# A change to a kernel

A Trainium2 kernel in raw Bass. Each change is traced through the code before it is run; then its result is given, and at the end why.

## The inputs

From the reference program:

~~~python
kernel_name = 'mk_recurrent_d4_jaxref_r8_efa8a8'
~~~

The reference program's inputs, by name, type and shape:

~~~text
L0_attn_x: float32 [2, 512, 256]
L0_attn_w_qkv: float32 [256, 6144]
L0_attn_w_o: float32 [2048, 256]
L0_ffn_gate_w: float32 [256, 8]
L0_ffn_w1: float32 [8, 256, 1024]
L0_ffn_b1: float32 [8, 1024]
L0_ffn_w2: float32 [8, 1024, 256]
L0_ffn_b2: float32 [8, 256]
L0_ffn_wd: float32 [8, 256, 32]
L0_ffn_wu: float32 [8, 32, 256]
L0_ffn_sw1: float32 [256, 1024]
L0_ffn_sb1: float32 [1024]
L0_ffn_sw2: float32 [1024, 256]
L0_ffn_sb2: float32 [256]
L0_ffn_swd: float32 [256, 32]
L0_ffn_swu: float32 [32, 256]
L1_attn_time_first: float32 [256]
L1_attn_time_mix_k: float32 [1, 1, 256]
L1_attn_time_mix_v: float32 [1, 1, 256]
L1_attn_time_mix_r: float32 [1, 1, 256]
L1_attn_xx: float32 [1, 1, 256]
L1_attn_aa: float32 [1, 1, 256]
L1_attn_bb: float32 [1, 1, 256]
L1_attn_pp: float32 [1, 1, 256]
L1_attn_w_key: float32 [256, 256]
L1_attn_w_value: float32 [256, 256]
L1_attn_w_rec: float32 [256, 256]
L1_attn_w_out: float32 [256, 256]
L1_ffn_weight: float32 [256, 256]
L1_ffn_scale_weight: float32 [256]
L1_ffn_bias: float32 [256]
L2_attn_w_qkv: float32 [256, 768]
L2_attn_w_dense: float32 [256, 256]
L2_ffn_Wg: float32 [8, 256, 256]
L2_ffn_Wu: float32 [8, 256, 256]
L2_ffn_Wd: float32 [8, 256, 256]
L2_ffn_Wr: float32 [256, 8]
L2_ffn_temperature: float32 [1]
L3_attn_wq: float32 [256, 256]
L3_attn_wk: float32 [256, 256]
L3_attn_wv: float32 [256, 256]
L3_attn_wo: float32 [256, 256]
L3_attn_lq1: float32 [32]
L3_attn_lk1: float32 [32]
L3_attn_lq2: float32 [32]
L3_attn_lk2: float32 [32]
L3_ffn_W1: float32 [1024, 256]
L3_ffn_W2: float32 [256, 1024]
L3_ffn_W3: float32 [1024, 256]
~~~

## The kernel

This version passes the check below. Parts that the changes do not touch are left out, as marked.

~~~python
from contextlib import ExitStack
import numpy as np
import concourse.bass as bass
from concourse import mybir
F32 = mybir.dt.float32
I32 = mybir.dt.int32
F32R = mybir.dt.float32r
ALU = mybir.AluOpType
ACT = mybir.ActivationFunctionType
AX = mybir.AxisListType
P = 128
B, S, D = 2, 512, 256
T = B * S
NT = T // P
DC = D // P
# ... lines 16 to 18 left out
NE, CAP, FF, RANK = 8, 160, 1024, 32
NF = FF // P
SLOTS = 2 * CAP
SROWS = [128, 128, SLOTS - 256]
# ... lines 23 to 36 left out
C_END = 1090
def constants():
    c = np.zeros((P, C_END), np.float32)
# ... lines 40 to 56 left out
def rounded(v):
    return bass.AP(tensor=TWIN[v.tensor.name], offset=v.offset, ap=v.ap)
def r(v):
    return rounded(v).bitcast(F32R)
# ... lines 61 to 66 left out
        self.eng, self.sem, self.n = eng, sem, 0
# ... lines 68 to 71 left out
def build(nc, a, out, layers=4):
    ctx = ExitStack()
    with ctx:
        def sem(name):
            return ctx.enter_context(nc.semaphore(name))
# ... lines 77 to 88 left out
        con = sb("con", [P, C_END])
# ... lines 90 to 96 left out
        ident = con[:, C_ID:C_ID + P]
        arenaB = twinned("arenaB", [P, 16384])
# ... lines 99 to 104 left out
        vals = part(arenaB, 0, NH * T, r="p (h t) -> p h t", h=NH)
        wqkv = [part(arenaC, 768 * q, 768, r="p (c w) -> p c w", c=DC) for q in range(2)]
# ... lines 107 to 110 left out
        acc = [part(arenaC, 11776 + S * b, S) for b in range(B)]
        xlo = s_tok[:, :, :].rearrange("p a d -> p (a d)").rearrange("p (c t) -> p c t", c=DC)
        wqkv_hi = [part(arenaD, 768 * q, 768, r="p (c w) -> p c w", c=DC) for q in range(2)]
        qlo = [part(arenaD, 1536 + 1024 * q, T) for q in range(2)]
        klo = [part(arenaD, 3584 + 1024 * q, T) for q in range(2)]
        acc_hi = [part(arenaD, 5632 + S * b, S) for b in range(B)]
# ... lines 117 to 130 left out
        hE = part(arenaC, 1280, NF * SLOTS, r="p (f n) -> p f n", f=NF)
        aE = arenaC[0:RANK, 3840:3840 + SLOTS]
        yE = [part(arenaC, 7168 + 768 * q, 768, r="p (s d) -> p s d", s=3) for q in range(2)]
        wexp_hi = [part(arenaC, 8704, 4096), part(arenaB, 0, 4096)]
# ... lines 135 to 137 left out
        hE_hi = part(arenaB, 4096, NF * SLOTS, r="p (f n) -> p f n", f=NF)
        xeT_lo = [part(arenaB, 6656 + 640 * q, 640, r="p (c n) -> p c n", c=DC) for q in range(2)]
        hS = part(arenaB, 0, NF * T, r="p (f t) -> p f t", f=NF)
        sw = part(arenaB, 8192, DC * FF + NF * D + DC * RANK + NF + D)
# ... lines 142 to 147 left out
        swu = arenaB[0:RANK, 12616:12616 + D]
        aS = arenaB[0:RANK, 12872:12872 + T]
        got = [part(arenaC, 8704 + NT * D * k, NT * D, r="p (t d) -> p t d", t=NT) for k in range(2)]
        gate = part(small, 0, DC * NE, r="p (c e) -> p c e", c=DC)
        gate_hi = part(small, 1440, DC * NE, r="p (c e) -> p c e", c=DC)
        lgT = arenaC[0:NE, 0:T]
# ... lines 154 to 157 left out
        before = part(small, 336, 128, r="p (t k e) -> p t k e", t=NT, k=2)
# ... lines 159 to 173 left out
        w_rwkv = part(arenaB, 13896, 4 * DC * D, r="p (i c o) -> p i c o", i=4, c=DC)
# ... lines 175 to 178 left out
        mixed = part(arenaB, 0, 3 * DC * T, r="p (i c t) -> p i c t", i=3, c=DC)
        kk, vv, rr = (part(arenaB, 6144 + 2048 * i, DC * T, r="p (c t) -> p c t", c=DC) for i in range(3))
# ... lines 181 to 185 left out
        qkv2 = part(arenaB, 0, NT * 768, r="p (t n) -> p t n", t=NT)
        rot = part(arenaB, 6144, 1024, r="p (t h e) -> p t h e", t=4, h=H2)
        prod = part(arenaB, 7168, 1024, r="p (t h e) -> p t h e", t=4, h=H2)
        ctx_tok = part(arenaB, 8192, NT * D, r="p (t n) -> p t n", t=NT)
        ctxT = part(arenaB, 10240, DC * T, r="p (c t) -> p c t", c=DC)
        tree = part(arenaB, 12288, 1024)
        sc2 = part(arenaB, 13312, 256, r="p (s u m) -> p s u m", s=2, u=2)
        mx2 = part(arenaB, 13568, 128, r="p (s m) -> p s m", s=2)
        wexp2 = [part(arenaD, 1536 * q, 1536, r="p (i c n) -> p i c n", i=3, c=DC) for q in range(2)]
        w_qkv2_hi = part(arenaC, 10752, DC * (768 + E2), r="p (c n) -> p c n", c=DC)
        wexp2_hi = [m.rearrange("p (i c n) -> p i c n", i=3, c=DC)
                    for m in (arenaB[:, 13696:15232], xn[:, 0:6, :].rearrange("p t d -> p (t d)"))]
# ... lines 198 to 205 left out
        w_qkv3_hi = part(arenaB, 0, DC * 768, r="p (c n) -> p c n", c=DC)
        w_gate3_hi = part(arenaB, 1536, DC * FF, r="p (c n) -> p c n", c=DC)
        w_up3_hi = part(arenaB, 3584, DC * FF, r="p (c n) -> p c n", c=DC)
# ... lines 209 to 220 left out
        kz = [s_tok[:, :, :].rearrange("p a d -> p (a d)").rearrange("p (c t) -> p c t", c=DC),
              part(arenaB, 5632, DC * T, r="p (c t) -> p c t", c=DC)]
        hid3 = part(arenaB, 8192, NF * T, r="p (f t) -> p f t", f=NF)
        sq3 = part(arenaD, 0, 1024, r="p (q n) -> p q n", q=2)
        step3 = part(small, 820, 256)
        rms = sb("rms", [P, NT, 32])
        rmsr = sb("rmsr", [P, NT, 32])
        lam_in = sb("lam_in", [P, 4, 32])
        lam = part(small, 1420, 8)
        put_at = sb("put_at", [P, NT, 2], I32)
        get_at = sb("get_at", [P, NT, 2], I32)
# ... lines 232 to 238 stand in the diff
        xe_in = [sem(f"xe_in{q}") for q in range(2)]
        sw_in, x_out = sem("sw_in"), sem("x_out")
        slots_zero, slots_put, rows_got = sem("slots_zero"), sem("slots_put"), sem("rows_got")
        rows_out = [sem(f"rows_out{q}") for q in range(2)]
        dve_link, pool_link = sem("dve_link"), sem("pool_link")
        filled = sem("filled")
        HALVES, ONES, ZEROS = 1, 2, 3
        ln_var, ln_rstd, xn_done = sem("ln_var"), sem("ln_rstd"), sem("xn_done")
        turn_ready, xnT_act, xnT_dve = sem("turn_ready"), sem("xnT_act"), sem("xnT_dve")
# ... lines 248 to 253 left out
        wqkv_rounded, wqkv_split = sem("wqkv_rounded"), sem("wqkv_split")
# ... lines 255 to 266 left out
        wlin_done, g_ready, vec_in = sem("wlin_done"), sem("g_ready"), sem("vec_in")
# ... lines 268 to 290 left out
        XLO = [xlo, None, xlo, xlo3]
        XT_ACT = [4 * n for n in range(5)]
        XT_DVE = [4 * sum(SPLIT[:n]) for n in range(5)]
        def quarter(v, i):
            return v[:, :, i * 256:(i + 1) * 256].rearrange("p c (t n) -> p t c n", t=2)
        HID_BANKS = 4
        def y_bank(s):
            return bank[6 + s // 2][0:SROWS[s], s % 2 * D:(s % 2 + 1) * D]
        def turned_bank(i):
            return bank[i][:, :].rearrange("p (t c n) -> p t c n", t=2, c=DC)
# ... lines 301 to 315 stand in the diff
            sp.dma_start(wo, a["wo"].rearrange("p (h d) -> p h d", h=NH)).then_inc(wo_in, 16)
            def load_first(e, q):
                sp.dma_start(wexp[q][:, 0:W_2], a["wexp"][e][:, 0:W_2] if isinstance(e, int) else
                             a["wexp"][bass.ds(e, 1), :, 0:W_2].rearrange("e p n -> (e p) n")).then_inc(w1exp_in[q], 16)
            def load_second(e, q):
                sp.dma_start(wexp[q][:, W_2:WPACK], a["wexp"][e][:, W_2:WPACK] if isinstance(e, int) else
                             a["wexp"][bass.ds(e, 1), :, W_2:WPACK].rearrange("e p n -> (e p) n")).then_inc(w2exp0_in[q], 16)
                sp.dma_start(wu[q], a["wu"][e]).then_inc(w2exp0_in[q], 16)
                sp.dma_start(b2[q], a["b2"][e].to_broadcast([P, D])).then_inc(w2exp0_in[q], 16)
            with sp.Fori(1, NH // 2) as pair:
                for q in range(2):
                    sp.wait_ge(proj_ready, 12 * pair + 6 * q - 6)
                    sp.dma_start(wqkv[q], a["wqkv"][bass.ds(2 * pair + q, 1)].rearrange("h p (c w) -> (h p) c w", c=DC)
                                 ).then_inc(wqkv_in[q], 16)
            def load_slots(e, q):
                r = a_slots(e)
                sp.dma_start(xe[q][:, 0:2, :], r[0:256, :].rearrange("(s p) d -> p s d", p=P)).then_inc(xe_in[q], 16)
                sp.dma_start(xe[q][0:SROWS[2], 2, :], r[256:SLOTS, :]).then_inc(xe_in[q], 16)
            def a_slots(e):
                if isinstance(e, int):
                    return slots_d[e * SLOTS:(e + 1) * SLOTS, :]
                return slots_d.rearrange("(e r) d -> e r d", e=NE)[bass.ds(e, 1)].rearrange("e r d -> (e r) d")
# ... lines 338 to 348 left out
            rows_e = rows_d.rearrange("(e r) d -> e r d", e=NE)
            def store_rows(e, q):
# ... lines 351 to 353 left out
                sp.dma_start(r[256:SLOTS, :], yE[q][0:SROWS[2], 2, :]).then_inc(rows_out[q], 16)
            with sp.Fori(0, NE // 2 - 1) as pair:
# ... lines 356 to 362 left out
            for q in range(2):
                store_rows(NE - 2 + q, q)
# ... lines 365 to 395 left out
                sp.wait_ge(e2_ready, 8 * E2 - 16)
                down_in(E2 - 1, 1)
                sp.wait_ge(e2_ready, 8 * E2)
                sp.dma_start(part(arenaD, 3072, 2048), a["wff3"][:, 0:2048]).then_inc(wgate3_in, 16)
                sp.dma_start(part(arenaD, 1536, DC * D), a["w3"][:, 1536:2048]).then_inc(wout3_in, 16)
            for i in range(NT // 2):
                sp.wait_ge(x_done, (layers - 1) * NT // 2 + i + 1)
                sp.dma_start(out[256 * i:256 * i + 256, :].rearrange("(n p) d -> p n d", p=P), x[:, 2 * i:2 * i + 2, :]).then_inc(x_out, 16)
            sp.wait_ge(x_out, 16 * NT // 2)
        @block.gpsimd
# ... lines 406 to 417 stand in the diff
            def rotary_attention():
                def heads(s0, which):
                    return qkv2[:, 4 * s0:4 * s0 + 4, which * D:(which + 1) * D]
                def table(at, half=None):
                    v = con[:, at:at + D]
                    if half is None:
                        return v.unsqueeze(1).to_broadcast([P, 4, D])
                    return v.rearrange("p (h two i) -> p h two i", h=H2, two=2)[:, :, half, :].unsqueeze(1).to_broadcast([P, 4, H2, 8])
                def halves(v, half):
                    return v.rearrange("p t (h two i) -> p t h two i", h=H2, two=2)[:, :, :, half, :]
# ... lines 428 to 442 left out
                            sc2[:, s0, u0, :].unsqueeze(2)
                        link(pool.tensor_tensor(dst, src[:, :, 0:w], src[:, :, w:2 * w], ALU.add))
                        src = dst
                pool.tensor_scalar(sc2, sc2, HD2 ** -0.5, None, ALU.mult).then_inc(sc_done, 1)
                pool.wait_ge(prob2_done, 2)
                for s0 in range(2):
                    for u0 in range(2):
                        w = sc2[:, s0, u0, :].rearrange("p (t h) -> p t h", h=H2).unsqueeze(3).to_broadcast([P, 4, H2, HD2])
                        v = heads(u0, 2).rearrange("p t (h e) -> p t h e", h=H2)
                        link(pool.tensor_tensor(rot if u0 == 0 else prod, v, w, ALU.mult))
# ... lines 453 to 459 stand in the diff
                                   ).then_inc(wqkv_rounded, 1)
                pool.wait_ge(wqkv_rounded, h + 1)
                pool.tensor_tensor(r(wqkv[q]), wqkv[q], rounded(wqkv_hi[q]), ALU.subtract).then_inc(wqkv_split, 1)
            def rest_k(h, q, b):
                sl = slice(b * S, (b + 1) * S)
                pool.wait_ge(kfull_done, 2 * h + b + 1)
                pool.tensor_tensor(r(klo[q][:, sl]), klo[q][:, sl], rounded(kT[q][:, sl]), ALU.subtract).then_inc(klo_done, 1)
            def split_sums(h, b):
                pool.wait_ge(acc_done, ACC0 + 8 * h + 4 * b + 4)
                pool.tensor_tensor(r(acc_hi[b]), acc[b], ones[:, 0:1].to_broadcast([P, S]), ALU.mult).then_inc(acc_rounded, 1)
                pool.wait_ge(acc_rounded, 2 * h + b + 1)
                pool.tensor_tensor(r(acc[b]), acc[b], rounded(acc_hi[b]), ALU.subtract).then_inc(acc_split, 1)
            def head(h, q, turn, first=False):
                if not first:
                    split_sums(h - 1, 1)
                split_qkv(h + 2, q, turn)
                rest_k(h + 1, 1 - q, 0)
# ... lines 477 to 483 stand in the diff
            head(0, 0, 1, first=True)
            with pool.Fori(0, NH // 2 - 2) as pair:
                head(2 * pair + 1, 1, pair + 1)
                head(2 * pair + 2, 0, pair + 2)
            head(NH - 3, 1, NH // 2 - 1)
            split_sums(NH - 3, 1)
            rest_k(NH - 1, 1, 0)
            split_sums(NH - 2, 0)
            rest_k(NH - 1, 1, 1)
# ... lines 493 to 495 left out
            for t in range(NT):
                for k in range(2):
                    pool.indirect_dma_start(out=slots_d, out_offset=bass.IndirectOffsetOnAxis(put_at[:, t, k:k + 1], 0),
                                            in_=xn[:, t, :], in_offset=None, bounds_check=NE * SLOTS - 1,
                                            oob_is_err=False).then_inc(slots_put, 16)
            def split_expert(e, w, hi, wd_hi_):
                for n, (v, h) in ((4, (w[:, 0:W_D], hi[:, 0:W_D])), (5, (w[:, W_D:W_B], wd_hi_)),
                                  (7, (w[:, W_2:W_2 + 1024], hi[:, -2048:-1024])), (9, (w[:, W_2 + 1024:WPACK], hi[:, -1024:]))):
                    pool.wait_ge(w_rounded, 9 * e + n)
                    pool.tensor_tensor(r(v), v, rounded(h), ALU.subtract).then_inc(w_split, 1)
            wd_flat = [v.rearrange("p c r -> p (c r)") for v in wd_hi]
            split_expert(0, wexp[0], wexp_hi[0], wd_flat[0])
            with pool.Fori(0, NE // 2 - 1) as pair:
                split_expert(2 * pair + 1, wexp[1], wexp_hi[1], wd_flat[1])
                split_expert(2 * pair + 2, wexp[0], wexp_hi[0], wd_flat[0])
            split_expert(NE - 1, wexp[1], wexp_hi[1], wd_flat[1])
            split_expert(NE, sw, sw_hi, sw_hi[:, W_D:W_B])
            for q in range(2):
                pool.wait_ge(rows_out[q], ROWS0 + 32 * NE // 2)
            for t in range(NT):
                for k in range(2):
                    pool.indirect_dma_start(out=got[k][:, t, :], out_offset=None, in_=rows_d,
                                            in_offset=bass.IndirectOffsetOnAxis(get_at[:, t, k:k + 1], 0),
                                            bounds_check=NE * SLOTS - 1, oob_is_err=False).then_inc(rows_got, 16)
            if layers > 1:
                rsqrt(1)
            def split_flat(n, v, hi):
                pool.tensor_tensor(r(hi), v, ones[:, 0:1].to_broadcast([P, v.shape[1]]), ALU.mult).then_inc(wq_rounded, 1)
                pool.wait_ge(wq_rounded, n)
                pool.tensor_tensor(r(v), v, rounded(hi), ALU.subtract).then_inc(wq_split, 1)
            if layers > 2:
# ... lines 527 to 529 left out
                for stage, (src, dst) in enumerate([(had_b, w_down3), (w_down3, had_b), (had_b, w_down3)]):
# ... lines 531 to 533 left out
                    pool.tensor_tensor(v[1][:, :, 1], v[0][:, :, 0], v[0][:, :, 1], ALU.subtract).then_inc(had_done, 1)
                    pool.wait_ge(had_done, 2 * stage + 2)
                rsqrt(2)
                rotary_attention()
            if layers > 3:
                pool.wait_ge(w3_in, 32)
                split_flat(2, part(arenaC, 2064, DC * 768), part(arenaB, 0, DC * 768))
                for i in (1, 0):
                    if i == 0:
                        rsqrt(3)
                    for n in range(2):
                        pool.wait_ge(ff3_rounded, 4 * (1 - i) + 2 * n + 2)
                        v, h = part(arenaD, 3072 + 2048 * i + 1024 * n, 1024), part(arenaB, 1536 + 2048 * i + 1024 * n, 1024)
                        pool.tensor_tensor(r(v), v, rounded(h), ALU.subtract).then_inc(ff3_split, 1)
# ... lines 548 to 551 left out
                    pool.tensor_tensor(sq3[:, t % 2, :], qk3[:, t, :], qk3[:, t, :], ALU.mult).then_inc(sq_done, 1)
                pool.wait_ge(rms_done, 1)
                for t in range(NT):
                    v = qk3[:, t, :].rearrange("p (g e) -> p g e", e=G3)
                    pool.tensor_tensor(v, v, rmsr[:, t, :].unsqueeze(2).to_broadcast([P, 32, G3]), ALU.mult).then_inc(qk_done, 1)
                for u in range(32):
                    pool.wait_ge(exp3_done, 4 * u + 4)
                    d = prob3[:, u % 2, :, 0:P]
                    pool.tensor_tensor(d, d, con[:, C_CAUSAL:C_CAUSAL + P].unsqueeze(1).to_broadcast([P, 4, P]), ALU.mult
                                       ).then_inc(causal_done, 1)
# ... lines 562 to 568 stand in the diff
                        o = bank[t // 2][:, (t % 2) * 256 + c * P:(t % 2) * 256 + (c + 1) * P]
                        mm = pe.transpose(o, xn[:, t, c * P:(c + 1) * P], ident)
                    mm.then_inc(turn_ready, 1)
            def turned(layer, i):
                if SPLIT[layer]:
                    pe.wait_ge(xnT_dve, XT_DVE[layer] + i + 1)
                else:
                    pe.wait_ge(xnT_act, XT_ACT[layer] + i + 1)
            turn_xn(0)
            def logits_rows():
                pe.wait_ge(gate_split, 1)
                for b in range(B):
                    for c in range(DC):
                        lhs, rhs = [m[:, c, :] for m in (gate_hi, gate)], [m[:, c, b * S:(b + 1) * S] for m in (xnT, xlo)]
                        product(pe, bank[b][0:NE, :], lhs, rhs, c == 0, False)
                        mm = pe.matmul(bank[b][0:NE, :], r(lhs[1]), r(rhs[1]), start=False, stop=c == DC - 1)
                    mm.then_inc(lgT_ready, 1)
            def logits_turn():
                pe.wait_ge(lgT_done, 2)
                for t in range(NT):
                    mm = pe.transpose(bank[2][:, t * NE:(t + 1) * NE], lgT[:, t * P:(t + 1) * P], ident[0:NE, 0:NE])
                mm.then_inc(logits_ready, 1)
            def places():
                pe.wait_ge(oh_done, 1)
                pe.matmul(bank[7][:, 0:128], con[:, C_TRI:C_TRI + P], oh.rearrange("p t k e -> p (t k e)"), start=True, stop=False)
# ... lines 594 to 596 left out
            def project_tile(h, q, n, first=False):
# ... lines 598 to 604 left out
                for c in range(DC):
                    mm = product(pe, bank[n % 3][:, :], [m[q][:, c, w * DH:(w + 1) * DH] for m in (wqkv_hi, wqkv)],
# ... lines 607 to 625 left out
            def head(h, q, first=False, last=False):
                for n in range(8):
# ... lines 628 to 631 left out
                    if tile is not None and not last:
                        if tile == 0:
                            pe.wait_ge(wqkv_split, h + 2)
# ... lines 635 to 642 left out
            pe.wait_ge(wqkv_split, 1)
            for n in range(6):
                project_tile(0, 0, n, first=True)
            pe.wait_ge(filled, ONES)
# ... lines 647 to 652 left out
            pe.wait_ge(wo_in, 16)
# ... lines 654 to 676 left out
            def hidden(e, q):
                pe.wait_ge(w_split, 4 * e + 2)
                pe.wait_ge(xeT_done, TURN0 + 2 * e + 2)
                for n in range(NF + 1):
# ... lines 681 to 685 left out
                    for c in range(DC):
                        w = [m[q][:, c, f * P:(f + 1) * P] if n else v[q][:, c, :] for m, v in ((w1_hi, wd_hi), (w1, wd))]
                        mm = product(pe, bank[2 + n % HID_BANKS][0:P if n else RANK, 0:SLOTS], w,
# ... lines 689 to 707 left out
            with pe.Fori(0, NE // 2 - 1) as pair:
# ... lines 709 to 713 left out
            hidden(NE - 2, 0)
            turn(NE - 1, NE // 2 - 1, 1)
            rows_of(NE - 2, NE // 2 - 1, 0)
            hidden(NE - 1, 1)
            rows_of(NE - 1, NE // 2 - 1, 1)
            pe.wait_ge(w_split, 4 * NE + 2)
            for b in range(B):
# ... lines 721 to 729 left out
            pe.wait_ge(shid_done, B * (NF + 1))
            pe.wait_ge(y_done, Y0 + 2 * NE)
            pe.wait_ge(w_split, 4 * NE + 4)
# ... lines 733 to 763 left out
            if layers > 1:
# ... lines 765 to 767 left out
                for i in (0, 2, 1):
                    for b in range(B):
                        pe.wait_ge(mix_done, B * (0, 2, 1)[i] + b + 1)
# ... lines 771 to 778 left out
                if layers > 2:
                    pe.wait_ge(wff3_in, 16)
                    turned(1, 3)
                    for i in range(4):
                        pe.matmul(bank[i][:, :], con[:, C_HAD:C_HAD + P], w_down3[:, 2 * i:2 * i + 2, :].rearrange("p f d -> p (f d)"),
# ... lines 784 to 901 left out
        def _(dve):
# ... lines 903 to 924 left out
            def statistics(layer, i):
                for t in (2 * i, 2 * i + 1):
                    ins = dve.bn_stats(stats[:, t, :], x[:, t, :])
                link(ins)
                for t in (2 * i, 2 * i + 1):
                    ins = dve.bn_aggr(meanvar[:, t, :], stats[:, t, :])
                link(ins)
                sl = slice(2 * i, 2 * i + 2)
                dve.tensor_scalar(veps[:, sl], meanvar[:, sl, 1], LN_EPS, None, ALU.add).then_inc(ln_var, 1)
            def normalised(layer, i):
                dve.wait_ge(ln_rstd, NT // 2 * layer + i + 1)
                for t in (2 * i, 2 * i + 1):
                    dve.tensor_scalar(xn[:, t, :], x[:, t, :], meanvar[:, t, 0:1], rstd[:, t:t + 1],
                                      ALU.subtract, ALU.mult).then_inc(xn_done, 1)
            def turned_rest(layer, i):
                if SPLIT[layer]:
                    dve.wait_ge(xnT_act, XT_ACT[layer] + i + 1)
                    dve.tensor_tensor(r(quarter(XLO[layer], i)), turned_bank(i), rounded(quarter(xnT, i)), ALU.subtract).then_inc(xnT_dve, 1)
            def between(layer):
                for i in range(NT // 2 + 2):
                    if i < NT // 2:
                        if layer >= 0:
                            residual(layer, i)
                        else:
                            dve.wait_ge(x_in[i], 16)
                        if layer + 1 < layers:
                            statistics(layer + 1, i)
                    if layer + 1 < layers:
                        if 1 <= i <= NT // 2:
# ... lines 954 to 960 stand in the diff
                sl = slice(b * S, (b + 1) * S)
                dve.scalar_tensor_tensor(r(qlo[q][:, sl]), bank[2 if b else 0][:, :], DH ** -0.5, rounded(qT[q][:, sl]),
                                         ALU.mult, ALU.subtract).then_inc(qlo_done, 1)
            for b in range(B):
                rest_q(0, 0, b)
            def row_max(h, n):
                dve.wait_ge(score_ready, 8 * h + n + 1)
                dve.tensor_reduce(negmax[:, n % 4:n % 4 + 1], bank[3 + n % 4][:, :], AX.X, ALU.max, negate=True
                                  ).then_inc(max_done, 1)
            def invert(h, n):
# ... lines 971 to 1002 left out
            dve.tensor_tensor(r(gate), gate, rounded(gate_hi), ALU.subtract).then_inc(gate_split, 1)
            dve.wait_ge(slots_zero, 16)
            head(0, 0, first=True)
            with dve.Fori(0, NH // 2 - 1) as pair:
                head(2 * pair + 1, 1)
                head(2 * pair + 2, 0)
            head(NH - 1, 1, last=True)
            invert(NH - 1, 7)
            accumulate(NH - 1, 7)
            values(NH - 1, 1, 0)
            values(NH - 1, 1, 1)
            def bc(v):
                return v.unsqueeze(2).to_broadcast([P, NT, NE])
            dve.wait_ge(con_in, 16)
            dve.wait_ge(logits_ready, 1)
            link(dve.tensor_copy(lg, bank[2][:, 0:64].rearrange("p (t e) -> p t e", t=NT)))
            def choose(k):
                link(dve.tensor_reduce(top[:, k, :], lg, AX.X, ALU.max))
                link(dve.tensor_tensor(eq, lg, bc(top[:, k, :]), ALU.is_equal))
                link(dve.tensor_tensor(eq, eq, iota, ALU.mult))
                link(dve.tensor_reduce(idx[:, :, k], eq, AX.X, ALU.min))
                link(dve.tensor_tensor(oh[:, :, k, :], iota, bc(idx[:, :, k]), ALU.is_equal))
            choose(0)
            dve.tensor_tensor(ex, lg, bc(top[:, 0, :]), ALU.subtract).then_inc(lg_shift, 1)
            link(dve.scalar_tensor_tensor(lg, oh[:, :, 0, :], OUT_OF_REACH, lg, ALU.mult, ALU.add))
            choose(1)
            dve.tensor_tensor(gap, top[:, 1, :], top[:, 0, :], ALU.subtract).then_inc(lg_shift, 1)
# ... lines 1030 to 1035 left out
            dve.memset(kslot[:, :, 0], 8.0 * SLOTS).then_inc(oh_done, 1)
            link(dve.memset(kslot[:, :, 1], 8.0 * SLOTS + CAP))
# ... lines 1038 to 1042 left out
            link(dve.scalar_tensor_tensor(base, idx, float(SLOTS), kslot, ALU.mult, ALU.add))
# ... lines 1044 to 1057 left out
            def rest_rows(e, q):
                for c in range(DC):
                    dve.wait_ge(xeT_rounded, 2 * e + c + 1)
                    dve.tensor_tensor(r(xeT_lo[q][:, c, :]), bank[c][:, 0:SLOTS], rounded(xeT[q][:, c, :]), ALU.subtract).then_inc(xeT_done, 1)
            def expert(e, q, pair, last=False):
                for f in range(NF + 1):
                    if f < NF:
                        dve.wait_ge(hid_done, HID0 + 9 * e + f + 2)
                        dve.tensor_copy(r(hE_hi[:, f, :]), bank[2 + (f + 1) % HID_BANKS][:, 0:SLOTS]).then_inc(h_rounded, 1)
                    if f:
                        dve.wait_ge(h_rounded, NF * e + f)
                        dve.tensor_tensor(r(hE[:, f - 1, :]), bank[2 + f % HID_BANKS][:, 0:SLOTS], rounded(hE_hi[:, f - 1, :]),
                                          ALU.subtract).then_inc(h_split, 1)
# ... lines 1071 to 1079 left out
            with dve.Fori(0, NE // 2 - 1) as pair:
                expert(2 * pair, 0, pair)
                expert(2 * pair + 1, 1, pair)
            expert(NE - 2, 0, NE // 2 - 1)
            expert(NE - 1, 1, NE // 2 - 1, last=True)
            for b in range(B):
                for f in range(NF + 1):
# ... lines 1087 to 1090 left out
                    if f:
                        dve.wait_ge(hS_rounded, NF * b + f)
                        dve.tensor_tensor(r(hS[:, f - 1, sl]), hS[:, f - 1, sl], rounded(hS_hi[b][:, f - 1, :]), ALU.subtract).then_inc(hS_split, 1)
            link(dve.tensor_scalar(sb2, sb2, 0.2, None, ALU.mult))
            dve.wait_ge(rows_got, 16 * 2 * NT)
            for k in range(2):
                for t in range(NT):
                    ins = dve.scalar_tensor_tensor(got[0][:, t, :], got[k][:, t, :], wt[:, t, k:k + 1], got[0][:, t, :] if k else sb2,
                                                   ALU.mult, ALU.add)
                link(ins)
            for i in range(NT // 2):
                dve.wait_ge(sh_ready, 2 * i + 2)
                dve.scalar_tensor_tensor(s_tok[:, 2 * i:2 * i + 2, :], bank[4 + i][:, :].rearrange("p (t d) -> p t d", t=2), 0.2,
                                         got[0][:, 2 * i:2 * i + 2, :], ALU.mult, ALU.add).then_inc(ffn_done, 1)
# ... lines 1105 to 1111 stand in the diff
                dve.sem_inc(z_done, 1)
                dve.wait_ge(inh_done, 1)
                link(dve.tensor_scalar(dist, inh, GOLD_C, None, ALU.subtract))
                dve.scalar_tensor_tensor(dist, dist, -1.0, dist, ALU.mult, ALU.max).then_inc(dist_done, 1)
                link(dve.tensor_scalar(zone, z2, Z_LO, None, ALU.is_ge))
                link(dve.scalar_tensor_tensor(zone, z2, 0.0, zone, ALU.is_le, ALU.mult))
            def golden_zone():
                dve.wait_ge(gexp_done, 2)
                link(dve.tensor_tensor(gw, gw, zone, ALU.mult))
                link(dve.tensor_reduce(red8[:, 0, :], gw, AX.X, ALU.add))
# ... lines 1122 to 1134 left out
            def golden_weights():
                def normal(v):
                    link(dve.tensor_reduce(red8[:, 4, :], v, AX.X, ALU.add))
                    link(dve.tensor_scalar(red8[:, 4, :], red8[:, 4, :], 1e-8, None, ALU.max))
                    link(dve.reciprocal(red8[:, 4, :], red8[:, 4, :]))
                    link(dve.tensor_tensor(v, v, per(red8[:, 4, :]), ALU.mult))
                normal(fb)
                link(dve.tensor_tensor(fb, fb, per(red8[:, 1, :]), ALU.mult))
                link(dve.tensor_scalar(red8[:, 1, :], red8[:, 1, :], -1.0, 1.0, ALU.mult, ALU.add))
                link(dve.tensor_tensor(gw, gw, per(red8[:, 1, :]), ALU.mult))
                link(dve.tensor_tensor(gw, gw, fb, ALU.add))
# ... lines 1146 to 1152 stand in the diff
                    for b in range(B):
                        dve.wait_ge(xnT_act, XT_ACT[1] + 2 * b + 2)
                        for c in range(DC):
                            ins = dve.tensor_scalar(mixed[:, i, c, b * S:(b + 1) * S], xnT[:, c, b * S:(b + 1) * S],
                                                    vec[:, i, c:c + 1], offs[:, i, c:c + 1], ALU.mult, ALU.add)
                        ins.then_inc(mix_done, 1)
                for i in (0, 2, 1):
                    mix(i)
                dve.wait_ge(wlin_in, 48)
                dve.tensor_tensor(w_lin, w_lin, lin_scale.unsqueeze(1).to_broadcast([P, DC, D]), ALU.mult).then_inc(wlin_done, 1)
                for b in range(B):
# ... lines 1164 to 1169 left out
                    link(dve.tensor_tensor(f[1], pp, f[0], ALU.subtract))
                    link(dve.tensor_tensor(f[2], w0, f[0], ALU.subtract))
                    link(dve.tensor_scalar(kk[:, :, sl], kk[:, :, sl], 0.0, None, ALU.min))
                    dve.tensor_copy(w0, f[2]).then_inc(low_done, 1)
                for b in range(B):
# ... lines 1175 to 1184 left out
                for b in range(B):
# ... lines 1186 to 1200 left out
                between(1)
            if layers > 2:
                dve.sem_inc(gu_done, GU0)
                dve.sem_inc(e2_done, E20)
                def gateup_rest(e, q):
                    dve.wait_ge(gateup_rounded, 2 * e + 2)
                    dve.tensor_tensor(r(wexp2[q][:, 0:2]), wexp2[q][:, 0:2], rounded(wexp2_hi[q][:, 0:2]), ALU.subtract).then_inc(gateup_split, 1)
                def down_rest(e, q):
                    dve.wait_ge(down_rounded, e + 1)
                    dve.tensor_tensor(r(wexp2[q][:, 2]), wexp2[q][:, 2], rounded(wexp2_hi[q][:, 2]), ALU.subtract).then_inc(down_split, 1)
# ... lines 1211 to 1226 left out
                def rest_gu(e, q, n):
                    v, h = (m[q][:, n // 2, n % 2 * S:(n % 2 + 1) * S] for m in (gu, gu_hi))
                    dve.wait_ge(gu_rounded, 4 * e + n + 1)
                    dve.tensor_tensor(r(v), v, rounded(h), ALU.subtract).then_inc(gu_split, 1)
# ... lines 1231 to 1244 left out
                def following(e, q, between=None):
                    for n in range(4):
                        mult(e + 1, 1 - q, n)
                        if between and n == 1:
                            between()
# ... lines 1250 to 1257 left out
                for u0 in range(2):
                    dve.tensor_tensor(sc2[:, :, u0, :], sc2[:, :, u0, :], mx2, ALU.subtract).then_inc(low2_done, 1)
# ... lines 1260 to 1265 left out
                following(E2 - 4, 0, between=divide)
# ... lines 1267 to 1276 left out
                between(2)
            if layers > 3:
# ... lines 1279 to 1283 left out
                link(dve.tensor_tensor(lam[:, 2:3], lam[:, 1:2], lam[:, 0:1], ALU.subtract))
                link(dve.tensor_scalar(lam[:, 2:3], lam[:, 2:3], LAMBDA_INIT, None, ALU.subtract))
# ... lines 1286 to 1292 left out
                def keys3(t):
                    dve.wait_ge(qT_done, t + 1)
                    dve.wait_ge(qkT_ready, t + 1)
                    for j in range(2):
                        dve.tensor_scalar(kz[j][:, :, t * P:(t + 1) * P], bank[4 + t % 4][:, 256:512].rearrange("p (c n) -> p c n", c=DC),
                                          con[:, C_SEL + j:C_SEL + j + 1], None, ALU.mult).then_inc(kz_done, 1)
# ... lines 1299 to 1327 left out
                for b in range(B):
# ... lines 1329 to 1331 left out
                for i in range(NT // 2):
                    dve.wait_ge(g3_ready, 2 * i + 2)
                    dve.tensor_scalar(g_tok[:, 2 * i:2 * i + 2, :].rearrange("p a d -> p (a d)"), bank[i][:, :], FF ** -0.5, None, ALU.mult
                                      ).then_inc(ffn_done, 1)
                between(3)
        @block.scalar
        def _(act):
            act.sem_inc(exp_done, EXP0)
            act.sem_inc(xeT_done, TURN0)
            def turned(layer):
# ... lines 1342 to 1347 stand in the diff
                act.mul(r(qT[q][:, b * S:(b + 1) * S]), bank[2 if b else 0][:, :], DH ** -0.5).then_inc(q_done, 1)
            def keys(h, q, b):
                act.wait_ge(proj_ready, 6 * h + 2 + 2 * b)
                act.copy(r(kT[q][:, b * S:(b + 1) * S]), bank[0 if b else 1][:, :])
                act.copy(klo[q][:, b * S:(b + 1) * S], bank[0 if b else 1][:, :]).then_inc(kfull_done, 1)
            def value_rows(h, q, b):
                act.wait_ge(proj_ready, 6 * h + 5 + b)
                act.copy(vT[q][:, b * S:(b + 1) * S], bank[1 + b][:, :]).then_inc(v_done, 1)
            def exponent(h, n):
                r = n % 4
# ... lines 1358 to 1360 left out
            def head(h, q, first=False, last=False):
                for n in range(8):
                    exponent(h, n)
                    if last:
                        if n in (3, 4):
                            act.wait_ge(lgT_ready, n - 2)
                            act.copy(lgT[:, (n - 3) * S:(n - 2) * S], bank[n - 3][0:NE, :]).then_inc(lgT_done, 1)
# ... lines 1368 to 1370 left out
                    if n in (2, 5):
                        keys(h + 1, 1 - q, n // 5)
                    if n >= 6:
                        if n == 6 and not first:
                            act.wait_ge(vals_done, VALS0 + 2 * h)
                        value_rows(h + 1, 1 - q, n - 6)
            act.wait_ge(filled, ONES)
            act.copy(ones_r[:, :].bitcast(F32R), ones[:, :]).then_inc(ones_rounded, 1)
            for b in range(B):
                queries(0, 0, b)
# ... lines 1381 to 1387 stand in the diff
                head(2 * pair + 1, 1)
                head(2 * pair + 2, 0)
            head(NH - 1, 1, last=True)
            act.wait_ge(lg_shift, 1)
            act.activation(ex, ex, ACT.Exp).then_inc(ex_done, 1)
            act.wait_ge(lg_shift, 2)
            act.activation(gap, gap, ACT.Exp).then_inc(ex_done, 1)
            def round_weights(w, hi, wd_hi_, n):
                if n < 4:
                    v, h = w[:, 512 * n:512 * n + 512], hi[:, 512 * n:512 * n + 512]
# ... lines 1398 to 1401 left out
                act.copy(r(h), v).then_inc(w_rounded, 1)
            wd_flat = [v.rearrange("p c r -> p (c r)") for v in wd_hi]
            def round_rows(e, q):
                for c in range(DC):
                    act.wait_ge(xeT_ready, 2 * e + c + 1)
                    act.copy(r(xeT[q][:, c, :]), bank[c][:, 0:SLOTS]).then_inc(xeT_rounded, 1)
            def expert(e, q, turn):
                last = turn is None
                act.wait_ge(y_done, Y0 + 2 * e)
                for n in range(NF + 1):
                    act.wait_ge(hid_ready, 9 * e + n + 1)
                    if n == 0:
                        act.activation(aE, bank[2][0:RANK, 0:SLOTS], ACT.Gelu).then_inc(hid_done, 1)
                    else:
                        v = bank[2 + n % HID_BANKS][:, 0:SLOTS]
# ... lines 1417 to 1430 left out
            for i in (0, 2):
                act.wait_ge(s_ready, 2 * i + 2)
                act.copy(g_tok[:, 2 * i:2 * i + 2, :].rearrange("p a d -> p (a d)"), bank[i][:, :]).then_inc(s_done, 1)
            round_rows(0, 0)
            with act.Fori(0, NE // 2 - 1) as pair:
                expert(2 * pair, 0, pair)
                expert(2 * pair + 1, 1, pair + 1)
            expert(NE - 2, 0, NE // 2 - 1)
            expert(NE - 1, 1, None)
            for b in range(B):
# ... lines 1441 to 1446 left out
                        ins = act.activation(aS[:, b * S:(b + 1) * S], bank[n % 4][0:RANK, :], ACT.Gelu)
                    ins.then_inc(shid_done, 1)
            def gate_silu(layer):
                g = g_tok if layer else s_tok
                for i in range(NT // 2):
                    if layer == 2:
                        act.wait_ge(e2_done, E20 + 8 * (E2 - 1) + 2 * i + 2)
                    else:
                        act.wait_ge(ffn_done, NT // 2 * (layer if layer < 3 else 2) + i + 1)
                    act.activation(g[:, 2 * i:2 * i + 2, :], g[:, 2 * i:2 * i + 2, :], ACT.Silu).then_inc(silu_done, 1)
# ... lines 1457 to 1463 stand in the diff
                        act.activation(kk[:, :, b * S:(b + 1) * S], kk[:, :, b * S:(b + 1) * S], ACT.Exp).then_inc(e_done, 1)
                        act.activation(first[:, 1, :, b:b + 1], first[:, 1, :, b:b + 1], ACT.Exp).then_inc(e_done, 1)
                for i in (0, 2):
                    if i:
                        act_exponentials()
                    for b in range(B):
                        for o in range(DC):
                            n = 2 * i + 2 * b + o
                            act.wait_ge(kvr_ready, n + 1)
                            v = bank[4 + n % 4][:, :]
# ... lines 1474 to 1478 left out
                if layers > 2:
                    for i in range(4):
                        act.wait_ge(had_ready, i + 1)
                        act.copy(had_b[:, 2 * i:2 * i + 2, :].rearrange("p f d -> p (f d)"), bank[i][:, :]).then_inc(had_copied, 1)
                gate_silu(1)
            def qkv_copy(layer, first=0, end=NT):
                for t in range(first, end):
# ... lines 1486 to 1488 left out
                    act.copy(qk, bank[b0][:, :]).then_inc(qkv_done, 1)
                    if layer == 2:
                        act.copy(z_raw[:, t, :], bank[b0 + 1][:, D:D + E2]).then_inc(z_copied, 1)
                    act.copy(v, bank[b0 + 1][:, 0:D]).then_inc(qkv_done, 1)
            if layers > 2:
                turned(2)
                act.sem_inc(silu2_done, 2)
                def round_gateup(e, q, turn):
                    act.wait_ge(w2exp_in[q], 16 * turn + 16)
                    for i in range(2):
                        act.copy(r(wexp2_hi[q][:, i]), wexp2[q][:, i]).then_inc(gateup_rounded, 1)
# ... lines 1500 to 1507 left out
                def round_down(e, q, turn):
                    act.wait_ge(wdown_in[q], 16 * turn + 16)
                    act.copy(r(wexp2_hi[q][:, 2]), wexp2[q][:, 2]).then_inc(down_rounded, 1)
# ... lines 1511 to 1536 left out
                if layers > 3:
                    act.wait_ge(w3_in, 32)
                    act.wait_ge(ctx_done, 2)
                    for n in range(4):
                        act.copy(r(part(arenaB, 3584 + 512 * n, 512)), part(arenaD, 5120 + 512 * n, 512)).then_inc(ff3_rounded, 1)
                for i in (0, 2):
                    act.wait_ge(ctxT_ready, 2 * i + 2)
                    act.copy(ctxT[:, :, i * 256:(i + 1) * 256].rearrange("p c (t n) -> p t c n", t=2),
                             bank[i][:, :].rearrange("p (t c n) -> p t c n", t=2, c=DC)).then_inc(ctxT_done, 1)
                gate_silu(2)
            if layers > 3:
                turned(3)
                act.wait_ge(wgate3_in, 16)
                for n in range(4):
                    act.copy(r(part(arenaB, 1536 + 512 * n, 512)), part(arenaD, 3072 + 512 * n, 512)).then_inc(ff3_rounded, 1)
# ... lines 1552 to 1554 left out
                def queries3(t):
                    act.wait_ge(qkT_ready, t + 1)
                    act.copy(q3T[:, :, t * P:(t + 1) * P], bank[4 + t % 4][:, 0:256].rearrange("p (c n) -> p c n", c=DC)
# ... lines 1558 to 1581 left out
def layout(i):
    f = {k: np.asarray(v) for k, v in i.items()}
    w = f["L0_attn_w_qkv"].reshape(DC, P, 3, NH, DH).transpose(3, 1, 0, 2, 4)
    d = {
        "x": f["L0_attn_x"].reshape(T, D),
        "con": constants(),
        "gate": _rows(f["L0_ffn_gate_w"]),
        "wqkv": w.reshape(NH, P, DC * 3 * DH),
        "wo": _rows(f["L0_attn_w_o"]),
        "wexp": np.stack([np.concatenate([_rows(f["L0_ffn_w1"][e]), _rows(f["L0_ffn_wd"][e]),
                                          f["L0_ffn_b1"][e].reshape(NF, P).T, _rows(f["L0_ffn_w2"][e])], 1) for e in range(NE)]),
        "wu": f["L0_ffn_wu"],
        "b2": f["L0_ffn_b2"].reshape(NE, 1, D),
# ... lines 1595 to 1616 left out
def kernel(**inputs):
# ... lines 1618 to 1627 left out
    return r.results[0]["out_x"].reshape(B, S, D)
~~~

## The check

Each version is built for the chip and then run in the instruction-level simulator with its race detector on. The run must end, and the outputs must be finite and agree with the reference within bounds. A version can fail by a data race, a semaphore race, a deadlock, NaN or inf, wrong values, a read of memory that it has not written, or a refusal by the build. The simulator fills memory that was never written with NaN and refuses most reads of bytes that still belong to an earlier tile. The race detector takes semaphore waits and drains, with what follows from them, as order. Queue order serves between TensorE's matmuls and transposes, except in the row-tile case below; on another engine it does not order a compute instruction's write after an earlier compute instruction's read, whatever the distance. It also counts as data races, when nothing orders them, two engines on one PSUM bank and 32-partition quadrant, reads included; two matmuls from different row tiles of one tiling mode into one bank and quadrant; and two Pool instructions in which different Q7 cores both read or both write the same 16 partitions, the cores being counted from each operand's start partition. A wait on an engine's compute instruction covers its earlier compute instructions. Most reads of SBUF or PSUM bytes last written under another tensor's name are refused, padding included.

## Change 1, to the kernel above

~~~diff
--- before.py
+++ after.py
@@ -232,7 +232,7 @@
         slots_d = nc.dram_tensor("slots", (NE * SLOTS, D), F32, kind="Internal").ap()
         rows_d = nc.dram_tensor("rows", (NE * SLOTS, D), F32, kind="Internal").ap()
         x_in = [sem(f"x_in{i}") for i in range(NT // 2)]
-        con_in, gate_in, wo_in = sem("con_in"), sem("gate_in"), sem("wo_in")
+        con_in, ident_in, wo_in = sem("con_in"), sem("ident_in"), sem("wo_in")
         wqkv_in = [sem(f"wqkv_in{q}") for q in range(2)]
         w1exp_in = [sem(f"w1exp_in{q}") for q in range(2)]
         w2exp0_in = [sem(f"w2exp0_in{q}") for q in range(2)]
@@ -301,15 +301,19 @@
         block = ctx.enter_context(nc.Block())
         @block.sync
         def _(sp):
+            def load_head(h):
+                sp.dma_start(wqkv[h], a["wqkv"][h].rearrange("p (c w) -> p c w", c=DC)).then_inc(wqkv_in[h], 16)
             for i in range(NT // 2):
                 sp.dma_start(x[:, 2 * i:2 * i + 2, :], a["x"][256 * i:256 * i + 256, :].rearrange("(n p) d -> p n d", p=P)).then_inc(x_in[i], 16)
-            sp.dma_start(con[:, :], a["con"]).then_inc(con_in, 16)
-            sp.dma_start(gate, a["gate"].rearrange("p (c e) -> p c e", c=DC)).then_inc(gate_in, 16)
+                if i == 1:
+                    sp.dma_start(con[:, 0:P], a["con"][:, 0:P]).then_inc(ident_in, 16)
+                    load_head(0)
+            load_head(1)
+            sp.dma_start(con[:, P:C_END], a["con"][:, P:C_END]).then_inc(con_in, 16)
+            sp.dma_start(gate, a["gate"].rearrange("p (c e) -> p c e", c=DC)).then_inc(vec_in, 16)
             sp.dma_start(part(small, 756, 16), a["vec"]).then_inc(vec_in, 16)
             sp.dma_start(temp, a["temp"].to_broadcast([P, 1])).then_inc(vec_in, 16)
             sp.dma_start(lam_in[:, :, :], a["lam"].to_broadcast([P, 128]).rearrange("p (i n) -> p i n", i=4)).then_inc(lam_in_s, 16)
-            for h in range(2):
-                sp.dma_start(wqkv[h], a["wqkv"][h].rearrange("p (c w) -> p c w", c=DC)).then_inc(wqkv_in[h], 16)
             sp.wait_ge(filled, ZEROS)
             sp.dma_start(slots_d.rearrange("(p n) d -> p n d", p=P),
                          arenaB[:, 0:NE * SLOTS // P * D].rearrange("p (n d) -> p n d", d=D)).then_inc(slots_zero, 16)
@@ -406,12 +410,11 @@
         def _(pool):
             pool.memset(mhalf[:, :], -0.5).then_inc(filled, 1)
             pool.memset(ones[:, :], 1.0).then_inc(filled, 1)
-            pool.memset(arenaB[:, 0:NE * SLOTS // P * D], 0.0).then_inc(filled, 1)
             for q in range(2):
                 pool.sem_inc(rows_out[q], ROWS0)
-            def rsqrt(layer):
+            def rsqrt(layer, quarters=range(NT // 2)):
                 pool.wait_ge(filled, HALVES)
-                for i in range(NT // 2):
+                for i in quarters:
                     sl = slice(2 * i, 2 * i + 2)
                     pool.wait_ge(ln_var, NT // 2 * layer + i + 1)
                     pool.tensor_tensor(rstd[:, sl], veps[:, sl], mhalf[:, sl], ALU.pow).then_inc(ln_rstd, 1)
@@ -453,7 +456,7 @@
                     pool.tensor_tensor(ctx_tok[:, 4 * s0:4 * s0 + 4, :], r3, p3, ALU.add).then_inc(ctx_done, 1)
                     pool.wait_ge(ctx_done, s0 + 1)
             link = Link(pool, pool_link)
-            rsqrt(0)
+            rsqrt(0, (0, 1))
             def split_qkv(h, q, turn):
                 pool.wait_ge(wqkv_in[q], 16 * turn + 16)
                 pool.tensor_tensor(r(wqkv_hi[q]), wqkv[q], ones[:, 0:1].unsqueeze(1).to_broadcast([P, DC, 3 * DH]), ALU.mult
@@ -477,7 +480,10 @@
                 split_sums(h, 0)
                 rest_k(h + 1, 1 - q, 1)
             pool.wait_ge(filled, ONES)
-            split_qkv(0, 0, 0)
+            pool.wait_ge(wqkv_rounded, 1)
+            pool.tensor_tensor(r(wqkv[0]), wqkv[0], rounded(wqkv_hi[0]), ALU.subtract).then_inc(wqkv_split, 1)
+            rsqrt(0, (2, 3))
+            pool.memset(arenaB[:, 0:NE * SLOTS // P * D], 0.0).then_inc(filled, 1)
             split_qkv(1, 1, 0)
             rest_k(0, 0, 0)
             rest_k(0, 0, 1)
@@ -562,7 +568,7 @@
         @block.tensor
         def _(pe):
             def turn_xn(layer):
-                pe.wait_ge(con_in, 16)
+                pe.wait_ge(con_in if layer else ident_in, 16)
                 for t in range(NT):
                     pe.wait_ge(xn_done, NT * layer + t + 1)
                     for c in range(DC):
@@ -954,7 +960,14 @@
                             normalised(layer + 1, i - 1)
                         if i >= 2:
                             turned_rest(layer + 1, i - 2)
-            between(-1)
+            for b in range(B):
+                for i in (2 * b, 2 * b + 1):
+                    dve.wait_ge(x_in[i], 16)
+                    statistics(0, i)
+                for i in (2 * b, 2 * b + 1):
+                    normalised(0, i)
+                for i in (2 * b, 2 * b + 1):
+                    turned_rest(0, i)
             iota = con[:, C_IOTA:C_IOTA + 64].rearrange("p (t e) -> p t e", t=NT)
             def rest_q(h, q, b):
                 dve.wait_ge(q_done, 2 * h + b + 1)
@@ -1105,7 +1118,7 @@
             def per(v):
                 return v.unsqueeze(2).to_broadcast([P, NT, E2])
             def golden_first():
-                dve.wait_ge(vec_in, 32)
+                dve.wait_ge(vec_in, 48)
                 link(dve.reciprocal(temp, temp))
                 dve.wait_ge(z_copied, NT)
                 link(dve.tensor_scalar(z2, z_raw, temp, None, ALU.mult))
@@ -1146,7 +1159,7 @@
                 normal(gw)
             between(0)
             if layers > 1:
-                dve.wait_ge(vec_in, 32)
+                dve.wait_ge(vec_in, 48)
                 link(dve.tensor_scalar(offs, vec[:, 0:3, :], -1.0, 1.0, ALU.mult, ALU.add))
                 link(dve.tensor_tensor(offs, offs, vec[:, 3:4, :].to_broadcast([P, 3, DC]), ALU.mult))
                 def mix(i):
@@ -1342,6 +1355,8 @@
                 for i in range(4):
                     act.wait_ge(turn_ready, NT * layer + 2 * i + 2)
                     act.copy(r(quarter(xnT, i)) if SPLIT[layer] else quarter(xnT, i), turned_bank(i)).then_inc(xnT_act, 1)
+            act.wait_ge(wqkv_in[0], 16)
+            act.copy(r(wqkv_hi[0]), wqkv[0]).then_inc(wqkv_rounded, 1)
             turned(0)
             def queries(h, q, b):
                 act.wait_ge(proj_ready, 6 * h + 1 + 2 * b)
@@ -1381,7 +1396,7 @@
                 keys(0, 0, b)
             value_rows(0, 0, 0)
             value_rows(0, 0, 1)
-            act.wait_ge(gate_in, 16)
+            act.wait_ge(vec_in, 48)
             act.copy(r(gate_hi), gate).then_inc(gate_rounded, 1)
             head(0, 0, first=True)
             with act.Fori(0, NH // 2 - 1) as pair:
@@ -1457,7 +1472,7 @@
             gate_silu(0)
             if layers > 1:
                 turned(1)
-                act.wait_ge(vec_in, 32)
+                act.wait_ge(vec_in, 48)
                 def act_exponentials():
                     for b in range(B):
                         act.wait_ge(low_done, b + 1)
~~~

### Trace

1. Hunks in order.
 - Semaphores: `gate_in` goes, `ident_in` comes.
 - SP: `con` is loaded in two pieces (`0:P` on `ident_in`, `P:C_END` on `con_in`). `load_head(0)` goes after x quarter 1 and `load_head(1)` after quarter 3. The gate load increments `vec_in`.
 - Pool: the arenaB zero memset moves later, and `rsqrt` gains `quarters`.
 - Pool: `rsqrt(0, (0, 1))`, then a bare wait on `wqkv_rounded` with the subtract for head 0, then `rsqrt(0, (2, 3))`, then the memset.
 - PE: layer 0 turns wait `ident_in`.
 - DVE: `between(-1)` becomes a loop over b, with two quarters per phase.
 - DVE and ACT: `vec_in` waits go from 32 to 48, and the gate wait becomes `vec_in` 48.
 - ACT: copies `wqkv[0]` into `wqkv_hi[0]` before `turned(0)`.

2. Is the identity inside `con[:, 0:P]`? `ident = con[:, C_ID:C_ID + P]`, and the value of `C_ID` is in lines left out. The two pieces 0:128 and 128:1090 are disjoint and together cover all of `con`. The printed lines show no fault, and this point stays unproved.

3. Who else relied on PE's early wait for all of `con`?
 - PE's `logits_turn` reads only `ident[0:NE, 0:NE]`.
 - `places()` reads `C_TRI` after `pe.wait_ge(oh_done, 1)`. DVE increments `oh_done` at `memset(kslot[:, :, 0])`, behind its own `dve.wait_ge(con_in, 16)`, so the order is transitive.
 - `iota` is first read in `choose(0)`, after that same wait.
 - `C_HAD` is read after `turn_xn` of a later layer or work behind it, and `con_in` is waited on there.
 - The rotary tables and `C_CAUSAL` on Pool come in layers 2 and 3. By then Pool has waited on `rows_out` and, in layer 2, on counts from DVE and ACT, all past the routing that waited `con_in`.
 - This closes for the printed readers.

4. `vec_in` now gets gate, vec and temp: 16 + 16 + 16 = 48. Could a wait be met by a mixture? The Trainium skill warns that DMAs sharing a semaphore fill intermediate counts from different engines. All four printed waits ask for 48, the full total, so they pass only when all three have landed. At ACT's first wait a 32 would be unsafe, and none is left in the printed lines. `act.wait_ge(vec_in, 48)` precedes `act.copy(r(gate_hi), gate)`. DVE's subtract rewrites `gate`; the wait before it is in lines left out and the change does not alter it.

5. Head 0 weights. ACT: `act.wait_ge(wqkv_in[0], 16)`, copy, `then_inc(wqkv_rounded, 1)`. Pool: `wait_ge(wqkv_rounded, 1)`, subtract, `wqkv_split` 1.
 - Can another increment meet Pool's wait of 1? The other incrementer is Pool's `split_qkv(1, 1, 0)`, which is issued after that wait, so only ACT's increment can reach 1. For h = 1 Pool waits 2 = ACT's 1 + Pool's 1, both needed. Head 2 waits 3. The counts match the former ones.
 - Pool has dropped its direct wait on `wqkv_in[0]`, but ACT's increment follows that wait, so the DMA write is ordered before Pool's read.
 - Pool rewrites `wqkv[0]` in place while ACT reads it? ACT's increment fires on completion, so the read is over.
 - PE waits `wqkv_split` 1, which covers ACT's write of `wqkv_hi[0]` through Pool.

6. The next write of these buffers: SP at pair 1, q 0 waits `proj_ready` 12 - 6 = 6, after all six head 0 tiles. It then raises `wqkv_in[0]` to 32, and Pool's `split_qkv(2, 0, 1)` waits 16 * 1 + 16 = 32 before rewriting `wqkv_hi[0]` at arenaD 0:768. ACT's wait of 16 lies before `proj_ready` 6, since PE needed ACT's product. At the last trip the increments come from the same unchanged chain. No semaphore race.

7. Legality of ACT's copy: both operands are [128, 2, 384] fp32 in SBUF, and the output is the float32r view of the twin, as in `act.copy(r(gate_hi), gate)`. The value is rounded on write, and the subtract reads back exactly that rounded value, so hi + lo still gives the weight. Names: the write is through `r(...)` and the read through `rounded(...)`, the same twin.

8. Layer 0 normalisation, b = 0. DVE waits `x_in[0]` and `x_in[1]`, and the statistics give `ln_var` 1 and 2. Pool's `rsqrt(0, (0, 1))` waits 1 and 2 and gives `ln_rstd` 1 and 2. DVE normalises t = 0..3, `xn_done` 4. PE turns tiles 0..3 into banks 0 and 1, `turn_ready` 4. ACT copies give `xnT_act` 2. `turned_rest(0, 0)` and `(0, 1)` wait 1 and 2.
 - For b = 1: `ln_var` 3 and 4, then Pool's `rsqrt(0, (2, 3))`, `ln_rstd` 3 and 4, `xn_done` 8, banks 2 and 3, `xnT_act` 4.
 - Every sequence keeps the order 0, 1, 2, 3, so `xnT_dve` still means the same quarters.

9. Deadlock between Pool and DVE? Between the two `rsqrt` calls Pool waits only `filled` 2 (its own memset) and `wqkv_rounded` 1. ACT gives the latter before `turned(0)`, needing only the DMA of head 0. SP issues that DMA and all x quarters before its first wait. ACT's copy needs neither `ones` nor DVE. The chain has no cycle.

10. DVE hazards. `meanvar` is completed by `link(ins)` before `veps`, and `normalised` reads it later still, so the stale pointer-scalar danger is met by a wait. `stats`, `meanvar`, `veps` and `rstd` are indexed per t, so quarters 2 and 3 never touch the bytes of 0 and 1. Layer 0 link calls stay at 2 per quarter, 8 in all, so the later link count is not shifted.

11. PSUM banks. DVE's read of bank i follows `xnT_act` i + 1, which is ACT's completed read, and PE's write of bank i precedes ACT's copy through `turn_ready`. While DVE reads bank 0 or 1, PE can be at most in the turns of banks 2 and 3, since it issues all eight turns before any projection, and the last four need DVE's b = 1 work. Projections reuse banks 0 to 2; their first-tile waits are in lines left out, yet they count the same `xnT_dve` events, whose order is intact.

12. The moved memset covers arenaB columns 0:5120 (8 * 320 / 128 * 256). `filled` goes 1, 2, 3 in the same order, so ONES and ZEROS keep their meaning.
 - Can it wipe live data? The first layer 0 tenant there is `vals`, which DVE fills in `head(0, 0)` or later, after `dve.wait_ge(slots_zero, 16)`. That follows SP's `wait_ge(filled, ZEROS)` and the DMA's completion. `wqkv`, `wqkv_hi`, `klo` and `qlo` lie in arenaC and arenaD; xlo lies in `s_tok`. Where `qT`, `kT`, `vT` and `xnT` lie is left out; had they shared these columns with `vals`, heads would clobber each other, so overlap is not indicated.
 - SP now blocks at ZEROS longer, and `wo` and later loads sit behind it. Pool needs only x, `wqkv[0]` and the layer 0 chain to get there, all issued before the block. DVE's `rest_q(0, 0, b)` before `slots_zero` needs PE and ACT with `wqkv_split` 1, `filled` 2 and step 8, nothing behind SP's block.

13. `rsqrt(1)`, `rsqrt(2)` and `rsqrt(3)` use the default `range(4)` and keep waits 4 * layer + i + 1. `con_in if layer else ident_in` picks a semaphore in Python. `gate_in` has no printed use left.

14. Weighing: no fault was found. The riskiest new access is ACT's write of `wqkv_hi[0]` read by Pool and PE, closed by `pool.wait_ge(wqkv_rounded, 1)` and then `wqkv_split` 1. Next is the late arenaB memset, closed by `dve.wait_ge(slots_zero, 16)`. The remaining doubt is `C_ID` and waits in lines left out. The forecast is a pass.

Verdict before the run: it passes the check (chance of passing: 88 in 100).

### Result

The version passed the check. It also gave the right result on a Trainium2 chip.

## Why change 1 passed

A near version failed with a semaphore race:

~~~text
SemaphoreRace: PE (I-879) waits for semaphore $104 con_in >= 16, which can be met by SP (I-54) (incremented it to 16) and also by SP (I-59) (incremented it to 32): on hardware the wait may pass after either.
~~~

From that version to this one (the hunks that bear on the fault; 4 others are left out):

~~~diff
--- before.py
+++ after.py
@@ -233,5 +233,5 @@
         rows_d = nc.dram_tensor("rows", (NE * SLOTS, D), F32, kind="Internal").ap()
         x_in = [sem(f"x_in{i}") for i in range(NT // 2)]
-        con_in, gate_in, wo_in = sem("con_in"), sem("gate_in"), sem("wo_in")
+        con_in, ident_in, wo_in = sem("con_in"), sem("ident_in"), sem("wo_in")
         wqkv_in = [sem(f"wqkv_in{q}") for q in range(2)]
         w1exp_in = [sem(f"w1exp_in{q}") for q in range(2)]
@@ -307,9 +307,9 @@
                 sp.dma_start(x[:, 2 * i:2 * i + 2, :], a["x"][256 * i:256 * i + 256, :].rearrange("(n p) d -> p n d", p=P)).then_inc(x_in[i], 16)
                 if i == 1:
-                    sp.dma_start(con[:, 0:P], a["con"][:, 0:P]).then_inc(con_in, 16)
+                    sp.dma_start(con[:, 0:P], a["con"][:, 0:P]).then_inc(ident_in, 16)
                     load_head(0)
             load_head(1)
             sp.dma_start(con[:, P:C_END], a["con"][:, P:C_END]).then_inc(con_in, 16)
-            sp.dma_start(gate, a["gate"].rearrange("p (c e) -> p c e", c=DC)).then_inc(gate_in, 16)
+            sp.dma_start(gate, a["gate"].rearrange("p (c e) -> p c e", c=DC)).then_inc(vec_in, 16)
             sp.dma_start(part(small, 756, 16), a["vec"]).then_inc(vec_in, 16)
             sp.dma_start(temp, a["temp"].to_broadcast([P, 1])).then_inc(vec_in, 16)
@@ -569,5 +569,5 @@
         def _(pe):
             def turn_xn(layer):
-                pe.wait_ge(con_in, 32 if layer else 16)
+                pe.wait_ge(con_in if layer else ident_in, 16)
                 for t in range(NT):
                     pe.wait_ge(xn_done, NT * layer + t + 1)
@@ -1027,5 +1027,5 @@
             def bc(v):
                 return v.unsqueeze(2).to_broadcast([P, NT, NE])
-            dve.wait_ge(con_in, 32)
+            dve.wait_ge(con_in, 16)
             dve.wait_ge(logits_ready, 1)
             link(dve.tensor_copy(lg, bank[2][:, 0:64].rearrange("p (t e) -> p t e", t=NT)))
~~~

The place that could most easily break is the split load of `con`. PE needs only the first piece early, and two DMAs are in flight with no wait between them.

In the near version both pieces incremented `con_in`, and PE waited for 16 of a final 32. The message names that wait and both SP increments, to 16 and to 32. The rule is in the message and in the Trainium skill on DMA completion: each DMA's 16 comes as separate engine increments, so two in flight on one semaphore can fill an intermediate count together. A sum of 16 then does not prove that `con[:, 0:P]` has landed, and PE could turn `xn` with unloaded columns.

Here `ident_in` has one incrementer, so `pe.wait_ge(con_in if layer else ident_in, 16)` asks for its full total in layer 0. `con_in` also has one incrementer, and `dve.wait_ge(con_in, 16)` and the later PE turns ask for its full total.

`vec_in` is still shared, by gate, vec and temp, but every printed wait on it asks for 48 = 3 × 16, which only all three loads can supply. A wait of 32 left at ACT's first wait, the one before `act.copy(r(gate_hi), gate)`, would be the same kind of fault (not run).

The trace in hindsight. The forecast was right. Step 4 came nearest to the deciding rule: it applied the shared-semaphore warning to `vec_in` and counted 48 = 3 × 16 at all four printed waits. The split of `con` was traced for coverage and readers in steps 2 and 3. That `ident_in` and `con_in` each have one incrementer was listed in step 1 but never stated as what keeps PE's early wait safe. Step 2 rested on the unprinted `C_ID`, step 11 on left-out projection waits, and step 12 partly on a guess about where `qT`, `kT`, `vT` and `xnT` lie. The pass settles these doubts for the checked run.

To carry over. When one DMA is split so that a consumer can start on the first piece, check that the early wait is on a semaphore that no other load in flight with that piece increments; a semaphore shared by loads in flight is safe only where every wait made while they may still be in flight asks for the sum of all of them.
